# A change to a kernel

A Trainium2 kernel in Tile for eight cores. Each change is traced through the code before it is run; then its result is given, and at the end why.

## The inputs

From the reference program:

~~~python
kernel_name = 'mk_conv_preact_d2_conv_nchw768_32eb48'
~~~

The reference program's inputs, by name, type and shape, before any split over the cores:

~~~text
x: bfloat16 [2, 768, 64, 64]
L0_conv_in_proj_w: bfloat16 [1536, 768]
L0_conv_conv_w: bfloat16 [1536, 1, 3, 3]
L0_conv_conv_b: bfloat16 [1536]
L0_conv_x_proj_w: bfloat16 [56, 1536]
L0_conv_dt_w: bfloat16 [1, 1536, 48]
L0_conv_dt_b: bfloat16 [1, 1536]
L0_conv_A_log: bfloat16 [1, 1536, 4]
L0_conv_D_param: bfloat16 [1, 1536]
L0_conv_ln_g: bfloat16 [1536]
L0_conv_ln_b: bfloat16 [1536]
L0_conv_out_proj_w: bfloat16 [768, 1536]
L1_conv_W_qkv: bfloat16 [768, 768]
L1_conv_W_out: bfloat16 [768, 768]
L1_conv_temp: bfloat16 [12, 1]
~~~

## The kernel

This version passes the check below.

~~~python
import concourse.bass as bass
import concourse.tile as tile
from concourse import mybir
from contextlib import ExitStack
from concourse.libnrt import PhysicalAddress, logical_to_physical_core_id, get_dma_mask_from_physical
from concourse.kernels.custom_comms.operand import DstId, remote_transfer
BF = mybir.dt.bfloat16
F32 = mybir.dt.float32
AF = mybir.ActivationFunctionType
ALU = mybir.AluOpType
AX = mybir.AxisListType
ET = mybir.EngineType
G8 = [list(range(8))]
H = 512
ARMS = 512
NU = 8
TK = 64
GROUPS = [(0, 1), (2, 3), (4, 5), (6,), (7,)]
LAG = 1
LA = 5
def input_shard_spec():
    q = ("core_b", "hbm")
    return {
        "L0_conv_in_proj_w": (q, None),
        "L0_conv_conv_w": (q, None, None, None),
        "L0_conv_conv_b": (q,),
        "L0_conv_x_proj_w": (None, q),
        "L0_conv_dt_w": (None, q, None),
        "L0_conv_dt_b": (None, q),
        "L0_conv_A_log": (None, q, None),
        "L0_conv_D_param": (None, q),
    }
def kernel(tc: tile.TileContext, ins: dict, outs: list) -> None:
    with tc.manual_schedule(engines={ET.PE, ET.Activation, ET.DVE, ET.Pool, ET.SP}):
        body(tc, ins, outs)
def body(tc, ins, outs):
    nc = tc.nc
    PE, V, S, P, SY = nc.tensor, nc.vector, nc.scalar, nc.gpsimd, nc.sync
    x = ins["x"].rearrange("b c h w -> b c (h w)")
    out = outs[0].rearrange("b c h w -> b c (h w)")
    def gather(dst, src, repeat, kind="repeat"):
        with tc.collective(replica_groups=G8, shared_outs=[dst], sems=1) as cc:
            (recv,) = cc.sems
            inc = cc.remote_dma_broadcast_einops(dst, src, remote_sem=recv, **{kind: repeat})
            cc.wait_inc(recv, inc, acquire=[dst])
    es = ExitStack()
    cst = es.enter_context(tc.tile_pool(name="cst", bufs=1))
    wrk = es.enter_context(tc.tile_pool(name="wrk", bufs=2))
    drm = es.enter_context(tc.tile_pool(name="drm", bufs=2, space=bass.MemoryType.DRAM))
    pp = es.enter_context(tc.psum_pool(name="pp", bufs=2))
    def psum(tag, shape=(128, H), dtype=F32):
        return pp.tile(list(shape), dtype, name=tag, tag=tag, bufs={"cv": 3, "ms": 1}.get(tag, 2))
    pid_sy = SY.snap(SY.partition_id())
    bsy = SY.snap(pid_sy // 4)
    inw = wrk.tile([128, 3, 768], BF, name="inw", tag="dgx", bufs=1)
    xtt = wrk.tile([128, 2, 6, H], BF, name="xtt", tag="rep")
    xt = [xtt[:, 0], xtt[:, 1]]
    xk = x.rearrange("b (k p) l -> b p k l", p=128)
    for h in range(2):
        for b in range(2):
            SY.dma_start(out=xt[b][:, 3 * h:3 * h + 3], in_=xk[b, :, 3 * h:3 * h + 3, bass.ds(pid_sy * H, H)])
    def small(shape, src, name, dtype=BF):
        t = cst.tile(shape, dtype, name=name)
        S.dma_start(out=t[:], in_=src)
        return t
    with nc.allow_non_contiguous_dma("small parameter loads"):
        cw_b = small([128, 3, 9], ins["L0_conv_conv_w"].rearrange("(j p) o a b -> p j (o a b)", p=128), "cw_b")
        cb_b = small([128, 3], ins["L0_conv_conv_b"].rearrange("(j p) -> p j", p=128), "cb_b")
        xpw = small([56, 384], ins["L0_conv_x_proj_w"][:, :], "xpw")
        dtw = small([128, 3, 48], ins["L0_conv_dt_w"].rearrange("o (j p) r -> p (o j) r", p=128), "dtw")
        dtb_b = small([128, 3], ins["L0_conv_dt_b"].rearrange("o (j p) -> p (o j)", p=128), "dtb_b")
        al_b = small([128, 3, 4], ins["L0_conv_A_log"].rearrange("o (j p) n -> p (o j) n", p=128), "al_b")
        dp_b = small([128, 3], ins["L0_conv_D_param"].rearrange("o (j p) -> p (o j)", p=128), "dp_b")
        tp_b = small([128, 12], ins["L1_conv_temp"].rearrange("h o -> (h o)").partition_broadcast(128), "tp_b")
    SY.dma_start(out=inw[:], in_=ins["L0_conv_in_proj_w"].rearrange("(j p) c -> p j c", p=128))
    xc = {}
    def load_x(c):
        xc[c] = wrk.tile([128, 6, H], BF, name="xc")
        SY.dma_start(out=xc[c][:], in_=xk[bass.ds(bsy, 1), :, :, c * H:(c + 1) * H].rearrange("b p k l -> p (b k) l"))
    stg = {}
    nt = {}
    def ow_nat(m):
        if m % 2 == 0:
            nt[m // 2] = wrk.tile([128, 2, 1536], BF, name="nat", tag=("Bc", "Bc", "yr")[m // 2])
        stg[m] = nt[m // 2][:, m % 2]
        SY.dma_start(out=stg[m], in_=ins["L0_conv_out_proj_w"][m * 128:(m + 1) * 128, :])
    load_x(0)
    pid_v = V.partition_id()
    bv = V.snap(pid_v // 4)
    pid_t = PE.partition_id()
    bt4 = PE.snap((pid_t // 4) * 4)
    ident = cst.tile([128, 128], BF, name="ident")
    identf = cst.tile([128, 128], F32, name="identf")
    for t in (ident, identf):
        P.memset(t[:], 1.0)
        P.affine_select(out=t[:], in_=t[:], compare_op=ALU.is_equal, fill=0.0, base=0,
                        pattern=[[-1, 128]], channel_multiplier=1)
    def band(shape, pattern, cm, width, val, name, dtype=F32, pool=None):
        t = pool[0].tile(shape, dtype, name=name, **pool[1]) if pool else cst.tile(shape, dtype, name=name)
        P.memset(t[:], val)
        P.affine_select(out=t[:], in_=t[:], compare_op=ALU.is_ge, fill=0.0, base=0,
                        pattern=pattern, channel_multiplier=cm)
        P.affine_select(out=t[:], in_=t[:], compare_op=ALU.is_ge, fill=0.0, base=width - 1,
                        pattern=[[-a, n] for a, n in pattern], channel_multiplier=-cm)
        return t
    eg = band([128, 6, 32], [[128, 6], [-24, 32]], 1, 24, 1.0 / 192.0, "eg")
    egt = band([32, 768], [[1, 768]], -24, 24, 1.0, "egt", BF)
    id64 = cst.tile([128, 64], F32, name="id64")
    P.tensor_tensor(id64[:], identf[:, 0:64], identf[:, 64:128], ALU.add)
    nhalf = cst.tile([128, 4], F32, name="nhalf")
    P.memset(nhalf[:], -0.5)
    def group_affine(mva, n, name):
        st = cst.tile([128, 6, n, 2], F32, name=name + "_s")
        V.tensor_reduce(st[:].rearrange("p k b s -> p (k b s)"), mva[:].rearrange("p r f -> p f r"), AX.X, ALU.add)
        g_ps = psum("ms", [32, n, 2])
        for k in range(6):
            PE.matmul(g_ps[:], eg[:, k, :], st[:, k], start=(k == 0), stop=(k == 5))
        g = cst.tile([32, n, 2], F32, name=name + "_g")
        V.tensor_copy(g[:], g_ps[:])
        v = cst.tile([32, n], F32, name=name + "_v")
        V.tensor_tensor(v[:], g[:, :, 0], g[:, :, 0], ALU.mult)
        V.tensor_tensor(v[:], g[:, :, 1], v[:], ALU.subtract)
        V.tensor_scalar(v[:], v[:], 0.0, 1e-5, ALU.max, ALU.add)
        r = cst.tile([32, n, 2], F32, name=name + "_r")
        P.tensor_tensor(r[:, :, 0], v[:], nhalf[0:32, 0:n], ALU.pow)
        V.scalar_tensor_tensor(r[:, :, 1], g[:, :, 0], -1.0, r[:, :, 0], ALU.mult, ALU.mult)
        r3 = cst.tile([32, 3, 2 * n], BF, name=name + "_r3")
        rf = r[:].rearrange("p b s -> p (b s)")
        V.tensor_copy(r3[:, 0], rf)
        V.tensor_tensor(rf, rf, r3[:, 0], ALU.subtract)
        V.tensor_copy(r3[:, 1], rf)
        V.tensor_tensor(r3[:, 2], rf, r3[:, 1], ALU.subtract)
        o_ps = psum("ms", [128, 6, 2 * n])
        for k in range(6):
            for i in range(3):
                PE.matmul(o_ps[:, k], egt[:, k * 128:(k + 1) * 128], r3[:, i], start=(i == 0), stop=(i == 2))
        o = cst.tile([128, 6, n, 2], F32, name=name + "_o")
        V.tensor_copy(o[:], o_ps[:].rearrange("p k (b s) -> p k b s", s=2))
        return o
    def square_mean(mv, n):
        tmp = wrk.tile([128, 12], F32, name="mtmp")
        V.tensor_tensor(tmp[:, 0:n], mv[:, :, 0], mv[:, :, 0], ALU.mult)
        V.tensor_tensor(mv[:, :, 1], mv[:, :, 1], tmp[:, 0:n], ALU.add)
    mv = cst.tile([128, 12, 2], F32, name="mv")
    nd = 8
    scr = wrk.tile([128, H], BF, name="scr", tag="db", bufs=6)
    for i in range(nd, 12):
        k, b = divmod(i, 2)
        S.activation(scr[:], xt[b][:, k], AF.Copy, scale=1.0 / H, accum_out=mv[:, i, 0:1])
        S.activation(scr[:], xt[b][:, k], AF.Square, scale=float(H) ** -0.5, accum_out=mv[:, i, 1:2])
    bs = cst.tile([128, 8, 6], F32, name="bs")
    for i in range(nd):
        k, b = divmod(i, 2)
        V.bn_stats(bs[:, i], xt[b][:, k])
        V.bn_aggr(mv[:, i], bs[:, i])
    square_mean(mv[:, 0:nd], nd)
    mva = cst.tile([128, 8, 24], F32, name="mva")
    gather(mva[:], mv[:].rearrange("p k s -> p (k s)"), "R p f -> S p R f")
    gate = drm.tile([1, 8], F32, name="gate")
    SY.dma_start(out=gate[:], in_=mva[0:1, :, 0])
    load_x(1)
    gb = wrk.tile([128, 2, 1536], BF, name="gbc", tag="yr")
    stg["g"], stg["b"] = gb[:, 0], gb[:, 1]
    for m in range(2):
        ow_nat(m)
    SY.dma_start(out=stg["g"], in_=ins["L0_conv_ln_g"][:].partition_broadcast(128))
    SY.dma_start(out=stg["b"], in_=ins["L0_conv_ln_b"][:].partition_broadcast(128))
    inT = wrk.tile([128, 6, 384], BF, name="inT", tag="xp", bufs=3)
    for k in range(6):
        tp = psum("ya", [128, 384], BF)
        for j in range(3):
            PE.transpose(tp[:, j * 128:(j + 1) * 128], inw[:, j, k * 128:(k + 1) * 128], ident[:])
        S.copy(inT[:, k], tp[:])
    def to_f32(t, shape, name):
        o = cst.tile(shape, F32, name=name)
        V.tensor_copy(o[:], t[:])
        return o
    cb = to_f32(cb_b, [128, 3], "cb")
    dtb = to_f32(dtb_b, [128, 3], "dtb")
    dp = to_f32(dp_b, [128, 3], "dp")
    dD = cst.tile([128, 3, 128], BF, name="dD")
    id3 = cst.tile([96, 32], F32, name="id3")
    cwr = cst.tile([96, 3, 4, 3], F32, name="cwr")
    for dx in range(3):
        P.tensor_copy(id3[32 * dx:32 * dx + 32], identf[32 * dx:32 * dx + 32, 32 * dx:32 * dx + 32])
        for c in range(4):
            P.tensor_copy(cwr[32 * dx:32 * dx + 32, :, c, :], cw_b[32 * c:32 * c + 32, :, dx:9:3])
    wc = cst.tile([96, 36, 32], BF, name="wc")
    V.tensor_tensor(wc[:], id3[:].unsqueeze(1).broadcast_to([96, 36, 32]),
                    cwr[:].rearrange("p j c d -> p (j c d)").unsqueeze(2).broadcast_to([96, 36, 32]), ALU.mult)
    xpT = cst.tile([128, 3, 56], BF, name="xpT")
    dtT = cst.tile([48, 384], BF, name="dtT")
    tp = psum("ya", [128, 3, 56], BF)
    for j in range(3):
        PE.transpose(tp[:, j], xpw[:, j * 128:(j + 1) * 128], ident[0:56, 0:56])
    S.copy(xpT[:], tp[:])
    tp = psum("ya", [48, 384], BF)
    for j in range(3):
        PE.transpose(tp[:, j * 128:(j + 1) * 128], dtw[:, j], ident[:])
    S.copy(dtT[:], tp[:])
    owT = cst.tile([128, 12, 768], BF, name="owT", tag="owT")
    wb = cst.tile([128, 6], F32, name="wb")
    def ow_prep(m):
        nat = stg[m]
        pr = wrk.tile([128, 1536], BF, name="owp", tag="yb")
        V.scalar_tensor_tensor(pr[:], nat, 1.0, stg["b"], ALU.mult, ALU.mult, accum_out=wb[:, m:m + 1])
        sm = wrk.tile([128, 1], F32, name="owm")
        V.scalar_tensor_tensor(nat, nat, 1.0, stg["g"], ALU.mult, ALU.mult, accum_out=sm[:])
        V.tensor_scalar(sm[:], sm[:], -1.0 / 1536.0, None, ALU.mult)
        V.tensor_scalar(nat, nat, sm[:], None, ALU.add)
    def ow_tr(m):
        for a, b in ((0, 8), (8, 12)):
            tp = psum("cv", [128, b - a, 128], BF)
            for k in range(a, b):
                PE.transpose(tp[:, k - a], stg[m][:, k * 128:(k + 1) * 128], ident[:])
            S.copy(owT[:, a:b, m * 128:(m + 1) * 128], tp[:])
    ga1 = group_affine(mva, 2, "g1")
    own = cst.tile([128, 6, 1, 2], F32, name="own")
    V.tensor_copy(own[:], ga1[:, :, bass.ds(bv, 1), :])
    inS = cst.tile([128, 6, 384], BF, name="inS")
    for k in range(6):
        V.tensor_scalar(inS[:, k], inT[:, k], own[:, k, 0, 0:1], None, ALU.mult)
    tb = cst.tile([128, 6], BF, name="tb")
    V.tensor_copy(tb[:], own[:, :, 0, 1])
    ib = cst.tile([128, 3], F32, name="ib")
    def in_bias():
        ps = psum("ms", [128, 3])
        for j in range(3):
            for k in range(6):
                PE.matmul(ps[:, j:j + 1], inT[:, k, j * 128:(j + 1) * 128], tb[:, k:k + 1], start=(k == 0), stop=(k == 5))
        V.tensor_copy(ib[:], ps[:])
    A = cst.tile([128, 3, 4], F32, name="A")
    xp, rp, u, xd, dgx, de, Bc, xs = {}, {}, {}, {}, {}, {}, {}, {}
    def in_proj(i, j):
        if j == 0:
            xp[i] = wrk.tile([128, 3, 10, 66], BF, name="xp", bufs=3)
            P.memset(xp[i][:, :, :, 0:66:65], 0.0)
            if i == 0:
                P.memset(xp[i][:, :, 0, :], 0.0)
            if i == 7:
                P.memset(xp[i][:, :, 9, :], 0.0)
        ps = psum("mm")
        for k in range(6):
            PE.matmul(ps[:], inS[:, k, j * 128:(j + 1) * 128], xc[i][:, k], start=(k == 0), stop=(k == 5))
        if 0 < i < 6 and j == 2:
            load_x(i + 2)
        def evac():
            S.activation(xp[i][:, j, 1:9, 1:65], ps[:].rearrange("p (a b) -> p a b", b=64),
                         AF.Identity, bias=ib[:, j:j + 1])
            if j == 2 and i > 0:
                if i > 1:
                    P.tensor_copy(xp[i - 1][:, :, 9, 1:65], xp[i][:, :, 1, 1:65])
                P.tensor_copy(xp[i][:, :, 0, 1:65], xp[i - 1][:, :, 8, 1:65])
                if i > 1:
                    spread(i - 1)
                if i == 7:
                    spread(7)
        return evac
    def in_proj_row():
        ps = psum("ms", [128, 3, 64])
        for j in range(3):
            for k in range(6):
                PE.matmul(ps[:, j], inS[:, k, j * 128:(j + 1) * 128], xc[1][:, k, 0:64], start=(k == 0), stop=(k == 5))
        for j in range(3):
            S.activation(xp[0][:, j, 9, 1:65], ps[:, j], AF.Identity, bias=ib[:, j:j + 1])
    def spread(i):
        rp[i] = wrk.tile([96, 3, 4, 660], BF, name="rep")
        for c in range(4):
            src = xp[i][32 * c:32 * c + 32].rearrange("p j a b -> p j (a b)")
            for dx in range(3):
                SY.dma_start(out=rp[i][32 * dx:32 * dx + 32, :, c, 0:658], in_=src[:, :, dx:dx + 658])
    def conv(i, j):
        ps = psum("cv")
        for dy in range(3):
            for c in range(4):
                PE.matmul(ps[32 * c:32 * c + 32].rearrange("p (a b) -> p a b", b=64), wc[:, (4 * j + c) * 3 + dy],
                          rp[i][:, j, c, dy * 66:dy * 66 + 528].rearrange("p (a b) -> p a b", b=66)[:, :, 0:64],
                          start=(dy == 0), stop=(dy == 2), tile_position=(0, 32 * c))
        def evac():
            if j == 0:
                u[i] = wrk.tile([128, 3, H], BF, name="u", bufs=3)
            S.activation(u[i][:, j], ps[:], AF.Silu, bias=cb[:, j:j + 1])
        return evac
    def xproj(i):
        ps = psum("ms", [56, H])
        for j in range(3):
            PE.matmul(ps[:], xpT[:, j], u[i][:, j], start=(j == 0), stop=(j == 2))
        def evac():
            xd[i] = wrk.tile([56, H], BF, name="xd")
            S.copy(xd[i][:], ps[:])
            def send():
                dgx[i] = wrk.tile([56, 8, H], BF, name="dgx", bufs=1)
                gather(dgx[i][:], xd[i][:], "R p f -> S p R f")
            return send
        return evac
    def xsum(i):
        Bc[i] = wrk.tile([128, 8, H], BF, name="Bc")
        ps = psum("ms", [56, H])
        for r in range(4):
            PE.matmul(ps[:], ident[0:56, 0:56], dgx[i][:, bass.ds(bt4 + r, 1), :].rearrange("p o f -> p (o f)"),
                      start=(r == 0), stop=(r == 3))
        def evac():
            xs[i] = wrk.tile([56, H], BF, name="xs")
            S.copy(xs[i][:], ps[:])
            if i == 0:
                return
            bcd = drm.tile([8, H], BF, name="bcd")
            SY.dma_start(out=bcd[:], in_=xs[i][48:56, :])
            for n in range(0, 8, 4):
                SY.dma_start(out=Bc[i][:, n:n + 4], in_=bcd[n:n + 4, :].rearrange("n t -> (n t)").partition_broadcast(128))
        return evac
    def rows0():
        for n in (0, 4, 1, 5, 2, 6, 3, 7):
            ps = psum("mm")
            PE.matmul(ps[:], ident[0:56, 48 + n:49 + n].broadcast_to([56, 128]), xs[0][:], start=True, stop=True)
            V.tensor_copy(Bc[0][:, n], ps[:])
    def dtproj(i):
        ps = [psum("mm"), psum("mm"), psum("ms")]
        for j in range(3):
            PE.matmul(ps[j][:], dtT[:, j * 128:(j + 1) * 128], xs[i][0:48, :], start=True, stop=True)
        def evac():
            de[i] = wrk.tile([128, 3, H], BF, name="de")
            for j in range(3):
                S.activation(de[i][:, j], ps[j][:], AF.Softplus, bias=dtb[:, j:j + 1])
        return evac
    hs = cst.tile([128, 12], F32, name="hs")
    V.memset(hs[:], 0.0)
    steps = [(k, j, n) for k in range(NU) for j in range(3) for n in range(4)]
    NS = len(steps)
    dA, db, hh, gg, dus, ya, yb, yr = {}, {}, {}, {}, {}, {}, {}, {}
    group_of = {k: g for g, ks in enumerate(GROUPS) for k in ks}
    def ahead(s):
        k, j, n = steps[s]
        if n == 0:
            dus[j] = wrk.tile([128, H], BF, name="du")
            V.tensor_tensor(dus[j][:], de[k][:, j], u[k][:, j], ALU.mult)
        dA[s] = wrk.tile([128, H], F32, name="dA", bufs=6)
        S.activation(dA[s][:], de[k][:, j], AF.Exp, scale=A[:, j, n:n + 1])
        db[s] = wrk.tile([128, H], BF, name="db", bufs=6)
        P.tensor_tensor(db[s][:], dus[j][:], Bc[k][:, n], ALU.mult)
    def scan(s):
        k, j, n = steps[s]
        hh[s] = wrk.tile([128, H], BF, name="hh", bufs=3)
        V.tensor_tensor_scan(hh[s][:], dA[s][:], db[s][:], hs[:, 4 * j + n:4 * j + n + 1], ALU.mult, ALU.add)
    def cmul(s):
        k, j, n = steps[s]
        gg[s] = wrk.tile([128, H], BF, name="g", bufs=5)
        V.tensor_tensor(gg[s][:], hh[s][:], Bc[k][:, 4 + n], ALU.mult)
        P.tensor_copy(hs[:, 4 * j + n:4 * j + n + 1], hh[s][:, H - 1:H])
    def yacc(s):
        k, j, n = steps[s]
        if n == 0:
            if j == 0:
                yb[k] = wrk.tile([128, 8, 3, TK], BF, name="yb")
            ya[j] = psum("ya")
            PE.matmul(ya[j][:], dD[:, j], u[k][:, j], start=True, stop=False)
        PE.matmul(ya[j][:], ident[:], gg[s][:], start=False, stop=(n == 3))
        def evac():
            S.copy(yb[k][:, :, j, :], ya[j][:].rearrange("p (s t) -> p s t", t=TK))
            def send():
                g = group_of[k]
                n0 = GROUPS[g].index(k)
                if n0 == 0:
                    yr[g] = wrk.tile([128, 8, 3, TO[g] + 2], BF, name="yr")
                    P.memset(yr[g][:, :, :, TO[g]:TO[g] + 1], 1.0)
                gather(yr[g][:, :, :, n0 * TK:(n0 + 1) * TK], yb[k][:], "R p S c f -> S p R c f", "rearrange")
            return (3 if k < NU - 1 else 0, send) if j == 2 else None
        return evac if n == 3 else None
    xr = cst.tile([128, 6, 2, 512], BF, name="xr")
    def xr_load(k):
        for b in range(2):
            SY.dma_start(out=xr[:, :, b, k * TK:(k + 1) * TK], in_=xk[b, :, :, bass.ds(pid_sy * TK + k * H, TK)])
    NG = len(GROUPS)
    TO = [TK * len(g) for g in GROUPS]
    OFF = [TK * g[0] for g in GROUPS]
    bs2 = cst.tile([128, 6, 2, NG, 6], F32, name="bs2")
    op = {}
    def split(k):
        n = TO[k]
        return [(slice(64 * b, 64 * b + n), 0, (0, 64 * b)) for b in range(2)] if n == 64 else [(slice(0, n), b, (0, 0)) for b in range(2)]
    def op_stats(k):
        n = TO[k]
        nb = 2 if n == 128 else 1
        ps = psum("ms", [128, nb, n + 1])
        for d in range(12):
            for b, (rw, f, pos) in enumerate(split(k)):
                if nb == 1:
                    y = yr[k][:, 4 * b + d // 3, d % 3, :]
                    PE.matmul(ps[rw, f], y[:, 0:n], y[:, 0:n + 1], start=(d == 0), stop=(d == 11), tile_position=pos)
        if nb == 2:
            for b in range(2):
                for d in range(12):
                    y = yr[k][:, 4 * b + d // 3, d % 3, :]
                    PE.matmul(ps[:, b], y[:, 0:n], y[:, 0:n + 1], start=(d == 0), stop=(d == 11))
        def rest():
            sm = wrk.tile([128, 2, 2], F32, name="sm")
            V.tensor_scalar(sm[:, 0:nb, 0], ps[:, :, n], 1.0 / 1536.0, None, ALU.mult)
            for f in range(nb):
                jk = wrk.tile([128, 128], BF, name="jk", bufs=1)
                V.scalar_tensor_tensor(jk[:, 0:n], ps[:, f, 0:n], 1.0 / 1536.0, (identf if nb == 2 else id64)[:], ALU.mult, ALU.mult,
                                       accum_out=sm[:, f, 1:2])
            vv = wrk.tile([128, 2], F32, name="vv")
            V.tensor_tensor(vv[:, 0:nb], sm[:, 0:nb, 0], sm[:, 0:nb, 0], ALU.mult)
            V.tensor_tensor(vv[:, 0:nb], sm[:, 0:nb, 1], vv[:, 0:nb], ALU.subtract)
            V.tensor_scalar(vv[:, 0:nb], vv[:, 0:nb], 0.0, 1e-5, ALU.max, ALU.add)
            op["rs", k] = wrk.tile([128, 2], F32, name="rs")
            P.tensor_tensor(op["rs", k][:, 0:nb], vv[:, 0:nb], nhalf[:, 0:nb], ALU.pow)
        return rest
    def op_mm(k, h, b=None):
        ps = psum("cv", [128, 384])
        sp = split(k)
        for d in range(12):
            for bb in ((0, 1) if b is None else (b,)):
                rw, f, pos = sp[bb]
                y = yr[k][:, 4 * bb + d // 3, d % 3, 0:TO[k]]
                if b is None:
                    PE.matmul(ps[rw], y, owT[:, d, 384 * h:384 * h + 384], start=(d == 0), stop=(d == 11), tile_position=pos)
                else:
                    PE.matmul(ps[:], y, owT[:, d, 384 * h:384 * h + 384], start=(d == 0), stop=(d == 11))
        def rest():
            z = op["z", h, b or 0] = wrk.tile([128, 384], BF, name="z", bufs=4)
            S.activation(z[:], ps[:], AF.Identity, scale=op["rs", k][:, (b or 0):(b or 0) + 1])
        return rest
    def op_tr(k, m):
        n = TO[k]
        nb = 2 if n == 128 else 1
        x1 = xr[:, m, :, OFF[k]:OFF[k] + n]
        ps = psum("cv", [128, 2, n])
        PE.matmul(ps[:], ident[:], x1, start=True, stop=False)
        for b in range(nb):
            PE.matmul(ps[:, b] if nb == 2 else ps[:].rearrange("p b t -> p (b t)"), op["z", m // 3, b][:, 128 * (m % 3):128 * (m % 3) + 128],
                      ident[:], start=False, stop=(b == nb - 1))
        def rest():
            S.activation(x1, ps[:], AF.Identity, bias=wb[:, m:m + 1])
            def stats():
                for b in range(2):
                    V.bn_stats(bs2[:, m, b, k], xr[:, m, b, OFF[k]:OFF[k] + n])
            return 3, stats
        return rest
    late, nat2 = {}, {}
    def late_load(name, m):
        nat2[name, m] = wrk.tile([128, 768], BF, name="nat2", bufs=3)
        SY.dma_start(out=nat2[name, m][:], in_=ins[name][m * 128:(m + 1) * 128, :])
    def late_weights(name, m):
        if m == 0:
            tag, nb = {"L1_conv_W_qkv": ("xc", 2), "L1_conv_W_out": ("xp", 3)}[name]
            late[name] = [wrk.tile([128, 3, 768], BF, name=name + str(h), tag=tag, bufs=nb) for h in range(2)]
        tp = psum("mm", [128, 6, 128], BF)
        for k in range(6):
            PE.transpose(tp[:, k], nat2[name, m][:, k * 128:(k + 1) * 128], ident[:])
        def evac():
            for h in range(2):
                S.copy(late[name][h][:, :, m * 128:(m + 1) * 128], tp[:, 3 * h:3 * h + 3])
        return evac
    def lw(name, k, m):
        return late[name][k // 3][:, k % 3, m * 128:(m + 1) * 128]
    W1, W2 = "L1_conv_W_qkv", "L1_conv_W_out"
    S.activation(A[:], al_b[:], AF.Exp)
    fill = [in_proj(0, 0)]
    in_bias()
    V.tensor_scalar(A[:], A[:], -1.0, None, ALU.mult)
    fill.append(in_proj(0, 1))
    for f in fill:
        f()
    in_proj(0, 2)()
    in_proj_row()
    spread(0)
    load_x(2)
    for m in range(2, 6):
        ow_nat(m)
    for m in range(4):
        ow_prep(m)
    for j in range(3):
        V.tensor_scalar(dD[:, j], ident[:], dp[:, j:j + 1], None, ALU.mult)
    f = [in_proj(1, 0), in_proj(1, 1)]
    for g in f:
        g()
    in_proj(1, 2)()
    f = [conv(0, j) for j in range(3)]
    for g in f:
        g()
    xproj(0)()()
    f = [in_proj(2, 0), in_proj(2, 1)]
    for g in f:
        g()
    in_proj(2, 2)()
    ow_tr(0)
    ow_tr(1)
    xsum(0)()
    f = [conv(1, j) for j in range(3)]
    for g in f:
        g()
    f = dtproj(0)
    f()
    rows0()
    xproj(1)()()
    ow_tr(2)
    ow_tr(3)
    plan, held = {}, []
    def conv_hold(i, j):
        held.append(conv(i, j))
    def at(k, s, fn, *a):
        plan.setdefault((k, s), []).append(lambda: fn(*a))
    for j in range(3):
        at(0, j // 2, in_proj, 3, j)
        at(0, 3, conv_hold, 2, j)
        at(0, 7 + j // 2, in_proj, 4, j)
    at(0, 2, xsum, 1)
    at(0, 4, dtproj, 1)
    at(0, 6, xproj, 2)
    at(0, 8, ow_prep, 4)
    at(0, 9, ow_prep, 5)
    at(0, 10, ow_tr, 4)
    at(0, 11, ow_tr, 5)
    for k in range(1, NU):
        if k + 1 < NU:
            at(k, 0, xsum, k + 1)
            at(k, 2, dtproj, k + 1)
        if k + 2 < NU:
            for j in range(3):
                at(k, j, conv_hold, k + 2, j)
            at(k, 4, xproj, k + 2)
        if k + 4 < NU:
            for j in range(3):
                at(k, (1, 3, 5)[j], in_proj, k + 4, j)
    for g in range(3):
        k = GROUPS[g][-1] + 1
        at(k, 9, op_stats, g)
        for b in range(2):
            at(k, 10 + b, op_mm, g, 0, b)
            at(k + 1, (1 if g == 2 else 7) + b, op_mm, g, 1, b)
        for m in range(3):
            at(k + 1, 0 if g == 2 else 6, op_tr, g, m)
            at(k + 1, 4 if g == 2 else 10, op_tr, g, 3 + m)
    at(7, 9, op_stats, 3)
    at(7, 10, op_mm, 3, 0)
    at(7, 11, op_mm, 3, 1)
    for k in range(NU):
        at(min(k // 2 + 1, 4), 7 + k % 2, xr_load, k)
    order = [(W1, 0), (W1, 1), (W1, 2), (W1, 3), (W1, 4), (W1, 5), (W2, 0), (W2, 1), (W2, 2), (W2, 3), (W2, 4), (W2, 5)]
    when = [(5, 3), (5, 4), (5, 5), (6, 0), (6, 1), (6, 2), (6, 4), (6, 5), (6, 6), (6, 7), (6, 8), (7, 0)]
    for i, (nm, m) in enumerate(order):
        if i < 3:
            at(5, 0, late_load, nm, m)
        at(*when[i], late_weights, nm, m)
        if i + 3 < 12:
            at(*when[i], late_load, *order[i + 3])
    for s in range(LA):
        ahead(s)
    deferred = []
    later = []
    def run(fns):
        for fn in fns:
            d = fn()
            if d:
                deferred.append(d)
    def flush(step=None):
        due = [d for n, d in later if n == 0]
        later[:] = [(n - 1, d) for n, d in later if n > 0]
        for d in due:
            d()
        for d in deferred:
            after = d()
            if after:
                later.append(after if isinstance(after, tuple) else (LAG, after))
        deferred.clear()
    for s in range(NS + 3):
        k, t = divmod(s, 12)
        if s + LA < NS:
            ahead(s + LA)
        flush()
        if s < NS:
            scan(s)
        if 0 <= s - 1 < NS:
            cmul(s - 1)
        if 0 <= s - 3:
            run([lambda: yacc(s - 3)])
        if s < NS or t == 0:
            run(plan.get((k, t), ()))
        if t == (2 if k else 4):
            deferred.extend(held)
            held.clear()
    flush()
    while later:
        flush()
    tail = [op_tr(3, m)() for m in range(6)]
    for n, f in tail:
        f()
    op_stats(4)()
    r = [op_mm(4, h) for h in range(2)]
    for f in r:
        f()
    r = []
    for m in range(6):
        r.append(op_tr(4, m)())
    for n, f in r:
        f()
    hsel = band([12, 768], [[1, 768]], -64, 64, 1.0, "hsel", pool=(wrk, dict(tag="xp", bufs=3)))
    hselb = cst.tile([12, 768], BF, name="hselb")
    P.tensor_copy(hselb[:], hsel[:])
    hmask = band([128, 6, 12], [[128, 6], [-64, 12]], 1, 64, 1.0, "hmask")
    mv2 = cst.tile([128, 12, 2], F32, name="mv2")
    for k in range(6):
        for b in range(2):
            V.bn_aggr(mv2[:, 2 * k + b], bs2[:, k, b].rearrange("p c s -> p (c s)"))
    square_mean(mv2[:], 12)
    mva2 = cst.tile([128, 8, 24], F32, name="mva2")
    gather(mva2[:], mv2[:].rearrange("p k s -> p (k s)"), "R p f -> S p R f")
    ga2 = group_affine(mva2, 2, "g2")
    def blocks(n, tag, **kw):
        t = wrk.tile([128, n, H], BF, name="sb_" + tag, tag=tag, **kw)
        return [t[:, k] for k in range(n)]
    B = [dict(), dict()]
    for b in range(2):
        B[b]["x1"] = [xr[:, k, b] for k in range(6)]
    t0, t1 = blocks(12, "rep"), blocks(12, "rep")
    B[0].update(xn=t0[:6], w=t0[6:], w2=t1[:6], wp=t1[6:])
    B[1].update(xn=blocks(6, "dgx", bufs=1), w=blocks(6, "Bc"), w2=blocks(6, "Bc"), wp=blocks(6, "yr"))
    def sb_norm(b):
        for k in range(6):
            V.tensor_scalar(B[b]["xn"][k], B[b]["x1"][k], ga2[:, k, b, 0:1], ga2[:, k, b, 1:2], ALU.mult, ALU.add)
        B[b]["nsq"] = cst.tile([128, 6], F32, name="nsq%d" % b)
    def sb_qkv(b, m):
        ps = psum(("mm", "cv")[m % 2])
        for k in range(6):
            PE.matmul(ps[:], lw(W1, k, m), B[b]["xn"][k], start=(k == 0), stop=(k == 5))
        S.activation(B[b]["w2"][m], ps[:], AF.Square, accum_out=B[b]["nsq"][:, m:m + 1])
        V.tensor_copy(B[b]["w"][m], ps[:])
    def sb_norms_exchange(b):
        B[b]["nsa"] = cst.tile([128, 8, 6], F32, name="nsa%d" % b)
        gather(B[b]["nsa"][:], B[b]["nsq"][:], "R p f -> S p R f")
    def sb_pi(b):
        inv = wrk.tile([128, 6], F32, name="inv")
        V.tensor_reduce(inv[:], B[b]["nsa"][:].rearrange("p r f -> p f r"), AX.X, ALU.add)
        V.tensor_scalar(inv[:], inv[:], 1e-24, None, ALU.max)
        V.reciprocal(inv[:], inv[:])
        sel = wrk.tile([128, 6, 12], BF, name="sel")
        for k in range(6):
            V.scalar_tensor_tensor(sel[:, k], hmask[:, k], inv[:, k:k + 1], tp_b[:], ALU.mult, ALU.mult)
        lgt = psum("ms", [128, 4, 12])
        for t in range(4):
            for k in range(6):
                PE.matmul(lgt[:, t], B[b]["w2"][k][:, t * 128:(t + 1) * 128], sel[:, k], start=(k == 0), stop=(k == 5))
        mx = wrk.tile([128, 4], F32, name="mx")
        V.tensor_reduce(mx[:], lgt[:], AX.X, ALU.max)
        e = wrk.tile([128, 4, 12], F32, name="e")
        V.tensor_tensor(e[:], lgt[:], mx[:].unsqueeze(2).broadcast_to([128, 4, 12]), ALU.subtract)
        S.activation(e[:], e[:], AF.Exp)
        sx = wrk.tile([128, 4], F32, name="sx")
        V.tensor_reduce(sx[:], e[:], AX.X, ALU.add)
        V.reciprocal(sx[:], sx[:])
        pit = wrk.tile([128, 4, 12], BF, name="pit")
        V.tensor_tensor(pit[:], e[:], sx[:].unsqueeze(2).broadcast_to([128, 4, 12]), ALU.mult)
        tp = psum("ms", [12, 4, 128], BF)
        for t in range(4):
            PE.transpose(tp[:, t], pit[:, t], ident[:])
        pi = wrk.tile([12, H], BF, name="pi")
        pis = wrk.tile([12, 1], F32, name="pis")
        S.activation(pi[:], tp[:].rearrange("h a b -> h (a b)"), AF.Copy, accum_out=pis[:])
        B[b]["pi"], B[b]["pis"] = pi, pis
    def sb_dots(b):
        dots = cst.tile([128, 12], F32, name="dots%d" % b)
        ps = psum("ms", [128, 6])
        for k in range(6):
            PE.matmul(ps[:, k:k + 1], hsel[:, k * 128:(k + 1) * 128], B[b]["pis"][:], start=True, stop=True)
        V.tensor_copy(dots[:, 6:12], ps[:])
        for k in range(6):
            ps = psum("ya")
            PE.matmul(ps[:], hselb[:, k * 128:(k + 1) * 128], B[b]["pi"][:], start=True, stop=True)
            V.tensor_tensor(B[b]["wp"][k], ps[:], B[b]["w"][k], ALU.mult)
            sc = wrk.tile([128, H], BF, name="sc", tag="du")
            V.scalar_tensor_tensor(sc[:], B[b]["wp"][k], 1.0, B[b]["w"][k], ALU.mult, ALU.mult, accum_out=dots[:, k:k + 1])
        B[b]["dta"] = cst.tile([128, 8, 12], F32, name="dta%d" % b)
        gather(B[b]["dta"][:], dots[:], "R p f -> S p R f")
    def sb_attn(b):
        ds = wrk.tile([128, 12], F32, name="ds")
        V.tensor_reduce(ds[:], B[b]["dta"][:].rearrange("p r f -> p f r"), AX.X, ALU.add)
        V.tensor_scalar(ds[:, 6:12], ds[:, 6:12], 1e-8, None, ALU.add)
        V.reciprocal(ds[:, 6:12], ds[:, 6:12])
        V.tensor_tensor(ds[:, 0:6], ds[:, 0:6], ds[:, 6:12], ALU.mult)
        V.tensor_scalar(ds[:, 0:6], ds[:, 0:6], 1.0, -1.0, ALU.add, ALU.mult)
        V.reciprocal(ds[:, 0:6], ds[:, 0:6])
        for k in range(6):
            V.tensor_scalar(B[b]["wp"][k], B[b]["wp"][k], ds[:, k:k + 1], None, ALU.mult)
    def out_blocks(b):
        if b == 0:
            spec = [("rep", 2, 15)] + [("u", 3, 3)] * 3 + [("de", 2, 3)] * 2 + [("yb", 2, 3)] * 2 + [("dA", 6, 2)] * 4 + [("g", 5, 1)] * 4
            pools = [wrk] * len(spec)
        else:
            spec = [("owT", 1, 18), ("rep", 2, 15), ("xc", 2, 6), ("xc", 2, 6), ("dgx", 1, 3)]
            pools = [cst] + [wrk] * 4
        tiles = [p.tile([128, n * H], BF, name="og%d_%d" % (b, i), tag=tg, bufs=nb) for i, (p, (tg, nb, n)) in enumerate(zip(pools, spec))]
        return tiles, [(i, j) for i, (_, _, n) in enumerate(spec) for j in range(n)]
    def sb_outs(b):
        tiles, blocks = out_blocks(b)
        with tc.collective(replica_groups=G8, shared_outs=[o[:] for o in tiles], sems=6, stream="out%d" % b) as cc:
            for m in range(6):
                yield
                mine = blocks[8 * m:8 * m + 8]
                cols = [tiles[i][:, j * H:(j + 1) * H] for i, j in mine]
                ps = psum("mm")
                for k in range(6):
                    PE.matmul(ps[:], lw(W2, k, m), B[b]["wp"][k], start=(k == 0), stop=(k == 5))
                ob = wrk.tile([128, H], BF, name="ob", tag="db", bufs=6)
                V.tensor_tensor(ob[:], ps[:], B[b]["x1"][m], ALU.add)
                runs = []
                for k in range(NU):
                    if runs and mine[k][0] == runs[-1][0]:
                        runs[-1][3] += 1
                    else:
                        runs.append([mine[k][0], mine[k][1], k, 1])
                for i, j, k, n in runs:
                    S.copy(tiles[i][:, j * H:(j + n) * H].rearrange("p (n t) -> p n t", t=H)[:, :, 0:TK],
                           ob[:, k * TK:(k + n) * TK].rearrange("p (n t) -> p n t", t=TK))
                for arm in tc.SwitchCoreId([ET.Pool, ET.SP], n=ARMS):
                    rank = arm.logical % 8
                    home = PhysicalAddress.from_phys(logical_to_physical_core_id(arm.logical - rank, arm.node_id_4, trn_type="TRN2"))
                    if rank == 0:
                        cc.wait_entry_barrier(synchronizes=cols)
                        cc.wait_inc(cc.sems[m], 7 * NU, acquire=cols)
                        for i, j, k, n in runs:
                            SY.dma_start(out=out[b, m * 128:(m + 1) * 128, k * H:(k + n) * H], in_=tiles[i][:, j * H:(j + n) * H])
                        continue
                    mask = get_dma_mask_from_physical(arm.pa.phys, home.phys)
                    lanes = [1 << e for e in range(15, -1, -1) if mask >> e & 1][:NU]
                    cc.remote_dma_fused([
                        remote_transfer(dst_ids=[DstId(rid=home.rid, pnc=home.pnc)], dma_engine_mask=lanes[k], remote_sem=cc.sems[m].sem,
                                        src=ob[:, k * TK:(k + 1) * TK], dst=cols[k][:, rank * TK:(rank + 1) * TK]) for k in range(NU)])
        yield
    sb_norm(0)
    for m in range(6):
        sb_qkv(0, m)
    sb_norms_exchange(0)
    sb_norm(1)
    for m in range(3):
        sb_qkv(1, m)
    sb_pi(0)
    sb_dots(0)
    for m in range(3, 6):
        sb_qkv(1, m)
    sb_norms_exchange(1)
    sb_attn(0)
    it = sb_outs(0)
    for _ in range(4):
        next(it)
    sb_pi(1)
    for _ in range(3):
        next(it)
    for _ in it:
        pass
    sb_dots(1)
    sb_attn(1)
    for _ in sb_outs(1):
        pass
    es.close()
~~~

## The check

Each version is built for the chip and then run in the instruction-level simulator with its race detector on. The run must end, and the outputs must be finite and agree with the reference within bounds. A version can fail by a data race, a semaphore race, a deadlock, NaN or inf, wrong values, a read of memory that it has not written, or a refusal by the build. The simulator fills memory that was never written with NaN and refuses most reads of bytes that still belong to an earlier tile. Tile gives a tile its slot at its first write; tiles of one tag take their slots in the order in which the code first writes them, while other ready work may be reordered; a deadlock over slots is found when the kernel is built. The race detector takes semaphore waits and drains, with what follows from them, as order. Queue order serves between TensorE's matmuls and transposes, except in the row-tile case below; on another engine it does not order a compute instruction's write after an earlier compute instruction's read, whatever the distance. It also counts as data races, when nothing orders them, two engines on one PSUM bank and 32-partition quadrant, reads included; two matmuls from different row tiles of one tiling mode into one bank and quadrant; and two Pool instructions in which different Q7 cores both read or both write the same 16 partitions, the cores being counted from each operand's start partition. A wait on an engine's compute instruction covers its earlier compute instructions. Most reads of SBUF or PSUM bytes last written under another tensor's name are refused, padding included.

## Change 1, to the kernel above

~~~diff
--- before.py
+++ after.py
@@ -16,7 +16,6 @@
 NU = 8
 TK = 64
 GROUPS = [(0, 1), (2, 3), (4, 5), (6,), (7,)]
-LAG = 1
 LA = 5
 def input_shard_spec():
     q = ("core_b", "hbm")
@@ -43,6 +42,18 @@
             (recv,) = cc.sems
             inc = cc.remote_dma_broadcast_einops(dst, src, remote_sem=recv, **{kind: repeat})
             cc.wait_inc(recv, inc, acquire=[dst])
+    sends = []
+    def pump():
+        if sends and not isinstance(sends[0], list):
+            dst, src, kw = sends[0]()
+            cm = tc.collective(replica_groups=G8, shared_outs=[dst], sems=1)
+            sends[0] = [cm, cm.__enter__(), dst, src, kw]
+        elif sends:
+            cm, cc, dst, src, kw = sends.pop(0)
+            (recv,) = cc.sems
+            inc = cc.remote_dma_broadcast_einops(dst, src, remote_sem=recv, **kw)
+            cc.wait_inc(recv, inc, acquire=[dst])
+            cm.__exit__(None, None, None)
     es = ExitStack()
     cst = es.enter_context(tc.tile_pool(name="cst", bufs=1))
     wrk = es.enter_context(tc.tile_pool(name="wrk", bufs=2))
@@ -247,7 +258,7 @@
         def evac():
             S.activation(xp[i][:, j, 1:9, 1:65], ps[:].rearrange("p (a b) -> p a b", b=64),
                          AF.Identity, bias=ib[:, j:j + 1])
-            if j == 2 and i > 0:
+            def halo():
                 if i > 1:
                     P.tensor_copy(xp[i - 1][:, :, 9, 1:65], xp[i][:, :, 1, 1:65])
                 P.tensor_copy(xp[i][:, :, 0, 1:65], xp[i - 1][:, :, 8, 1:65])
@@ -255,6 +266,7 @@
                     spread(i - 1)
                 if i == 7:
                     spread(7)
+            return (1, halo) if j == 2 and i > 0 else None
         return evac
     def in_proj_row():
         ps = psum("ms", [128, 3, 64])
@@ -268,7 +280,7 @@
         for c in range(4):
             src = xp[i][32 * c:32 * c + 32].rearrange("p j a b -> p j (a b)")
             for dx in range(3):
-                SY.dma_start(out=rp[i][32 * dx:32 * dx + 32, :, c, 0:658], in_=src[:, :, dx:dx + 658])
+                (S if i < 2 and c % 2 else SY).dma_start(out=rp[i][32 * dx:32 * dx + 32, :, c, 0:658], in_=src[:, :, dx:dx + 658])
     def conv(i, j):
         ps = psum("cv")
         for dy in range(3):
@@ -290,11 +302,10 @@
             S.copy(xd[i][:], ps[:])
             def send():
                 dgx[i] = wrk.tile([56, 8, H], BF, name="dgx", bufs=1)
-                gather(dgx[i][:], xd[i][:], "R p f -> S p R f")
-            return send
+                return dgx[i][:], xd[i][:], dict(repeat="R p f -> S p R f")
+            return 0, lambda: sends.append(send)
         return evac
     def xsum(i):
-        Bc[i] = wrk.tile([128, 8, H], BF, name="Bc")
         ps = psum("ms", [56, H])
         for r in range(4):
             PE.matmul(ps[:], ident[0:56, 0:56], dgx[i][:, bass.ds(bt4 + r, 1), :].rearrange("p o f -> p (o f)"),
@@ -304,12 +315,14 @@
             S.copy(xs[i][:], ps[:])
             if i == 0:
                 return
+            Bc[i] = wrk.tile([128, 8, H], BF, name="Bc")
             bcd = drm.tile([8, H], BF, name="bcd")
             SY.dma_start(out=bcd[:], in_=xs[i][48:56, :])
             for n in range(0, 8, 4):
                 SY.dma_start(out=Bc[i][:, n:n + 4], in_=bcd[n:n + 4, :].rearrange("n t -> (n t)").partition_broadcast(128))
         return evac
     def rows0():
+        Bc[0] = wrk.tile([128, 8, H], BF, name="Bc")
         for n in (0, 4, 1, 5, 2, 6, 3, 7):
             ps = psum("mm")
             PE.matmul(ps[:], ident[0:56, 48 + n:49 + n].broadcast_to([56, 128]), xs[0][:], start=True, stop=True)
@@ -363,8 +376,8 @@
                 if n0 == 0:
                     yr[g] = wrk.tile([128, 8, 3, TO[g] + 2], BF, name="yr")
                     P.memset(yr[g][:, :, :, TO[g]:TO[g] + 1], 1.0)
-                gather(yr[g][:, :, :, n0 * TK:(n0 + 1) * TK], yb[k][:], "R p S c f -> S p R c f", "rearrange")
-            return (3 if k < NU - 1 else 0, send) if j == 2 else None
+                return yr[g][:, :, :, n0 * TK:(n0 + 1) * TK], yb[k][:], dict(rearrange="R p S c f -> S p R c f")
+            return (4 if k < 6 else 0, lambda: sends.append(send)) if j == 2 else None
         return evac if n == 3 else None
     xr = cst.tile([128, 6, 2, 512], BF, name="xr")
     def xr_load(k):
@@ -475,27 +488,23 @@
     f = [in_proj(1, 0), in_proj(1, 1)]
     for g in f:
         g()
-    in_proj(1, 2)()
+    in_proj(1, 2)()[1]()
     f = [conv(0, j) for j in range(3)]
     for g in f:
         g()
-    xproj(0)()()
+    xproj(0)()[1]()
+    pump()
+    pump()
     f = [in_proj(2, 0), in_proj(2, 1)]
     for g in f:
         g()
-    in_proj(2, 2)()
+    in_proj(2, 2)()[1]()
+    xsum(0)()
+    f = dtproj(0)
+    f()
     ow_tr(0)
     ow_tr(1)
-    xsum(0)()
-    f = [conv(1, j) for j in range(3)]
-    for g in f:
-        g()
-    f = dtproj(0)
-    f()
     rows0()
-    xproj(1)()()
-    ow_tr(2)
-    ow_tr(3)
     plan, held = {}, []
     def conv_hold(i, j):
         held.append(conv(i, j))
@@ -503,35 +512,42 @@
         plan.setdefault((k, s), []).append(lambda: fn(*a))
     for j in range(3):
         at(0, j // 2, in_proj, 3, j)
-        at(0, 3, conv_hold, 2, j)
-        at(0, 7 + j // 2, in_proj, 4, j)
-    at(0, 2, xsum, 1)
-    at(0, 4, dtproj, 1)
-    at(0, 6, xproj, 2)
+        at(0, 1, conv, 1, j)
+        at(0, 7, conv_hold, 2, j)
+        at(0, 9 + j // 2, in_proj, 4, j)
+    at(0, 3, xproj, 1)
+    at(0, 4, ow_tr, 2)
+    at(0, 5, ow_tr, 3)
+    at(0, 6, xsum, 1)
+    at(0, 8, dtproj, 1)
     at(0, 8, ow_prep, 4)
     at(0, 9, ow_prep, 5)
-    at(0, 10, ow_tr, 4)
-    at(0, 11, ow_tr, 5)
+    at(0, 10, xproj, 2)
+    at(0, 11, ow_tr, 4)
+    at(1, 0, ow_tr, 5)
+    shift = {1: 4, 2: 1}
     for k in range(1, NU):
+        h = shift.get(k, 0)
         if k + 1 < NU:
-            at(k, 0, xsum, k + 1)
-            at(k, 2, dtproj, k + 1)
+            at(k, h, xsum, k + 1)
+            at(k, h + 2, dtproj, k + 1)
         if k + 2 < NU:
             for j in range(3):
-                at(k, j, conv_hold, k + 2, j)
-            at(k, 4, xproj, k + 2)
+                at(k, h + j, conv_hold, k + 2, j)
+            at(k, h + 4, xproj, k + 2)
         if k + 4 < NU:
             for j in range(3):
                 at(k, (1, 3, 5)[j], in_proj, k + 4, j)
     for g in range(3):
         k = GROUPS[g][-1] + 1
-        at(k, 9, op_stats, g)
+        o = 0 if g == 2 else 6
+        at(k, 11, op_stats, g)
         for b in range(2):
-            at(k, 10 + b, op_mm, g, 0, b)
-            at(k + 1, (1 if g == 2 else 7) + b, op_mm, g, 1, b)
+            at(k + 1, o + b, op_mm, g, 0, b)
+            at(k + 1, o + 2 + 2 * b, op_mm, g, 1, b)
         for m in range(3):
-            at(k + 1, 0 if g == 2 else 6, op_tr, g, m)
-            at(k + 1, 4 if g == 2 else 10, op_tr, g, 3 + m)
+            at(k + 1, o + 3, op_tr, g, m)
+            at(k + 1 + (o + 6) // 12, (o + 6) % 12, op_tr, g, 3 + m)
     at(7, 9, op_stats, 3)
     at(7, 10, op_mm, 3, 0)
     at(7, 11, op_mm, 3, 1)
@@ -545,30 +561,31 @@
         at(*when[i], late_weights, nm, m)
         if i + 3 < 12:
             at(*when[i], late_load, *order[i + 3])
-    for s in range(LA):
-        ahead(s)
-    deferred = []
-    later = []
+    deferred, later, nxt = [], [], [0]
     def run(fns):
         for fn in fns:
             d = fn()
             if d:
                 deferred.append(d)
-    def flush(step=None):
+    def flush():
+        pump()
         due = [d for n, d in later if n == 0]
         later[:] = [(n - 1, d) for n, d in later if n > 0]
-        for d in due:
-            d()
-        for d in deferred:
+        for d in due + deferred:
             after = d()
             if after:
-                later.append(after if isinstance(after, tuple) else (LAG, after))
+                later.append(after)
         deferred.clear()
+    def run_ahead(upto):
+        while nxt[0] <= min(upto, NS - 1) and steps[nxt[0]][0] in de:
+            ahead(nxt[0])
+            nxt[0] += 1
+    run_ahead(LA - 1)
     for s in range(NS + 3):
         k, t = divmod(s, 12)
-        if s + LA < NS:
-            ahead(s + LA)
+        run_ahead(s + LA)
         flush()
+        run_ahead(s)
         if s < NS:
             scan(s)
         if 0 <= s - 1 < NS:
@@ -577,11 +594,10 @@
             run([lambda: yacc(s - 3)])
         if s < NS or t == 0:
             run(plan.get((k, t), ()))
-        if t == (2 if k else 4):
+        if t == (shift.get(k, 0) if k else 6) + 2:
             deferred.extend(held)
             held.clear()
-    flush()
-    while later:
+    while deferred or later or sends:
         flush()
     tail = [op_tr(3, m)() for m in range(6)]
     for n, f in tail:
~~~

### Trace

**Step 1. Hunks in order.**
- `LAG` is removed; its only user was `flush`.
- `sends` and `pump()` are new: one call enters a collective, the next broadcasts, waits and exits.
- `in_proj`'s evac returns `(1, halo)` instead of doing the halo (tags "xp", "rep").
- `spread` puts some DMAs on the Activation queue for i < 2.
- `xproj` queues its gather of `dgx[i]` (tag "dgx", bufs=1).
- `Bc[i]` is created later, in the xsum evac or in `rows0`.
- The yb gather is queued, with delay 4 for k < 6 and 0 otherwise.
- The prologue is reordered; conv(1), xproj(1), ow_tr(2) and ow_tr(3) go into the loop.
- The plan gets new steps and `shift`; `op_*` steps move (PSUM "cv", "ms").
- `flush` calls `pump()` first; `run_ahead` replaces `ahead(s + LA)`; the final loop drains `sends`.

**Step 2. Cost of a deferral.** In a loop trip the order is `run_ahead`, `flush()`, `run_ahead(s)`, scan, cmul, yacc, plan. In `flush`, `pump()` comes first, then `due` is taken from `later`, then `due + deferred` runs. A result `(n, d)` is appended after `due` was taken, so n = 0 runs one flush later. An xproj planned at step s therefore goes: evac in flush s+1; `sends.append` in flush s+2, after that flush's pump; collective entry in flush s+3; broadcast and `wait_inc` in flush s+4. A consumer planned at s+4 or later is traced after the write.

**Step 3. Prologue.** `xproj(0)()[1]()` appends the send, and two `pump()` calls enter and complete it, so `dgx[0]` is written before `xsum(0)()`. `in_proj(1, 2)()[1]()` fills xp[1] row 0; xp[0] row 9 was written by `in_proj_row` before `spread(0)`. `in_proj(2, 2)()[1]()` spreads 1, so rp[1] exists for conv(1). `Bc[0]` in `rows0` needs a "Bc" slot; nat[0] is released by `ow_tr(0)` and `ow_tr(1)` just above. That closes.

**Step 4. xproj(1) and xsum(1).** The lines are `at(0, 3, xproj, 1)` and `at(0, 6, xsum, 1)`. conv(1) runs at (0,1) and its evacs in flush 2, so u[1] is ready for xproj(1). Is `dgx[1]` written before xsum(1) is traced?
- s=3: the plan runs xproj(1), and its evac goes into `deferred`.
- s=4: flush runs the evac, which copies xd[1]; `(0, ...)` goes to `later`.
- s=5: pump finds `sends` empty; `due` then appends the send.
- s=6: pump finds a callable: `dst, src, kw = sends[0]()` makes `dgx[1]`, and `cm.__enter__()` opens the collective. No broadcast yet. The plan then runs xsum(1), whose four matmuls read `dgx[i][:, bass.ds(bt4 + r, 1), :]`.
- s=7: pump pops the list and only now emits `cc.remote_dma_broadcast_einops(dst, src, ...)` and `cc.wait_inc(recv, inc, acquire=[dst])`.

The distance is three steps and four are needed. There is no KeyError, since `dgx[1]` exists from s=6. The wait that would publish the data follows the matmuls in the code, so xsum(1) carries no dependence on it.

**Step 5. Could an earlier send shift this favourably?** At s=3 to 6 the only other `later` item is the halo of in_proj(3,2): evac in flush 2, halo in flush 4. It does not touch `sends`, and `pump()` advances once per flush. No other call to pump lies between, so step 4 stands.

**Step 6. What the bytes hold.** Tag "dgx" has one slot: first inw, then dgx[0]. At xsum(1) that slot has not received this gather's data. It still holds bytes written under the name of dgx[0], or counts as a tile with no write at all. A dependency tracker makes the later acquire wait for the matmuls, not the reverse. Peers may also begin writing once the entry barrier is met, with nothing ordering those writes against the matmuls, so a race is a second face of the same fault. The local broadcast is emitted later than the read, and a DMA carries roughly 2 µs of fixed completion cost by the Trainium skill's DMA page. The stale read is therefore the more likely first meeting.

**Step 7. The other gathers.**
- xproj(2) at (0,10): written in flush (1,2); xsum(2) at (1,4). Closes.
- xproj(3) at (1,8): ready to enter from flush 11, after yb[0]'s gather has used pumps 9 and 10; written in (2,0), xsum(3) at (2,1). Closes.
- xproj(4) at (2,5): pumps 8 and 9. yb[1], appended in flush (2,8), gets pumps 10 and 11; `op_stats(0)` at (2,11) is after that flush. Closes with no slack.
- xproj(6): pumps (4,7) and (4,8); yb[3] gets 9 and 10 before (4,11). yb[6]: pumps (7,5) and (7,6), before (7,9). yb[7] is drained by `while deferred or later or sends`.

Only xsum(1) is too early.

**Step 8. Slots and banks.** conv_hold(2) takes all three "cv" slots at (0,7) and gives them back in flush 9; nothing at step 8 uses "cv". At (4,0), conv_hold(6,0) and three `op_tr` make four "cv" tiles for three slots. The op_tr evacs run in flush (4,1), ahead of the held evac at (4,3); with slots from a free pool the fourth takes an op_tr slot, and S needs no later PE work. That should close. At (2,3) dtproj and in_proj want three "mm" tiles; the dtproj evac comes first on S, so that resolves.

"xp": xp[4] at (0,9) needs xp[1], last read by spread(1) and the halo of 2. "rep": rp[2] in flush 4 needs rp[0], read by conv(0). "Bc": Bc[1] is written in flush (0,7), after ow_tr(3) at (0,5). `run_ahead` stops while `de[1]` is missing; dtproj(1) at (0,8) gives it in flush 9, in time for step 12. "z": four tiles for each of the first three groups and two for each of the last two, used before reuse.

**Step 9. Weighing.** One fault is certain from the printed lines: xsum(1) reads `dgx[1]` one flush before its broadcast and wait are emitted. It is met at unit 1. The forecast is a refused read of unwritten or another tile's bytes; a data race with the peers' writes is the alternative report, and a deadlock at build is less likely.

Verdict before the run: it reads memory that it has not written, or goes out of bounds (chance of passing: 5 in 100).

### Result

The version read memory that it had not written, or went out of bounds.

~~~text
concourse.bass_interp.WorkerFailure: Worker process crashed during simulation: 1 (exit code 1), 2 (exit code 1), 3 (exit code 1), 4 (exit code 1), 5 (exit code 1), 6 (exit code 1), 7 (exit code 1), 8 (exit code 1)
Worker 1 raised RuntimeError: Attempt to read data for sbuf tensor dgx_864 (id: 125) accessed memory that's potentially conflicting with
- dgx_531 (line 304, id: 74)
(The other workers' errors are in this exception's `raised`, and on stderr.)
~~~

## Trying a fix

Step 4 already found this fault. dgx_864 is then dgx[1], read by xsum(1) at step 6, and dgx_531, made at line 304, is dgx[0], whose bytes still fill the one "dgx" slot until pump broadcasts at step 7.

~~~diff
--- before.py
+++ after.py
@@ -519,5 +519,5 @@
     at(0, 4, ow_tr, 2)
     at(0, 5, ow_tr, 3)
-    at(0, 6, xsum, 1)
+    at(0, 7, xsum, 1)
     at(0, 8, dtproj, 1)
     at(0, 8, ow_prep, 4)
~~~

Flush 7 now emits the broadcast and the wait before xsum(1) is traced, and flush 8 writes xs[1] and Bc[1] before dtproj(1) at step 8. The single "ms" slot passes from xsum(1) to dtproj(1) through that evac, and de[1] still comes in flush 9, before step 12. The other gathers close by the same count. The remaining risk is the four "cv" tiles at (4,0) or a race that the crash hid. Chance of passing: 82 in 100.

The patched version passed the check.

The run confirms that the one moved line is enough. It also shows that the "cv" tiles at (4,0) close, and that no race was hidden behind the crash. The patched version was not run on a chip. The patch cures the fault and adds no wait statement: the matmuls of `xsum(1)` now come after `wait_inc` in the code, so they wait for its count. It gives up one step of `xsum(1)`'s lead, so `dtproj(1)` follows in the step whose flush writes `xs[1]`. No other place shows the slip.

## Why change 1 failed

The rule that decides the case is a settled fact of the tools: `wait_inc` executes nothing by default, and of this core's reads and writes of the acquired buffer only the later ones wait for the count. The matmuls come earlier in the code, so they do not wait for that count.

The first kernel was protected because `xproj(1)()()` ran the whole gather before the loop. On a chip the matmuls could sum the wrong unit's projection, so harm follows from the code (not run).

The trace in hindsight. Step 4 decided it, and step 2's four-step distance and step 7's pump counts hold; the patched version passed with only `xsum(1)` moved, which fits them. Step 6's sentence that the later acquire is made to wait for the matmuls holds only as the dependency tracker's order, since `wait_inc` itself executes nothing that could wait. Step 6 left open whether the slot would hold bytes of `dgx[0]` or count as unwritten; the message settles it as the former. Its race with the peers' writes was not reported in the failing run and does not arise in the patched version, where the reads follow the wait. Step 8's slot closures rested partly on how free slots are handed out; the patched version built and ran through, so they held there.

To carry over. When a gather is split over a pumped queue, count flushes from the producer's plan step to the call that emits the broadcast and `wait_inc`, and check that every consumer is traced after it; creating the tile and entering the collective do not make a read wait for the data.
